# A change to a kernel

A Trainium2 kernel in Tile. Each change is traced through the code before it is run; then its result is given, and at the end why.

## The inputs

From the reference program:

~~~python
kernel_name = 'mk_adj_preln_d4_adj_128_a4db48'
~~~

The reference program's inputs, by name, type and shape:

~~~text
x: float32 [8, 2048, 128]
adj: int32 [2048, 2048]
L0_gnn_W: float32 [128, 128]
L0_gnn_a: float32 [1, 256]
L1_gnn_W: float32 [128, 128]
L1_gnn_a: float32 [256]
L3_gnn_W: float32 [128, 128]
L3_gnn_a: float32 [256, 1]
L3_gnn_node_weights: float32 [2048]
L3_gnn_node_bias: float32 [2048]
L3_gnn_ln_gamma: float32 [128]
L3_gnn_ln_beta: float32 [128]
~~~

## The kernel

This version passes the check below. Lines that stand in the diff are not repeated here, as marked.

~~~python
from contextlib import ExitStack
import concourse.bass as bass
import concourse.tile as tile
from concourse import mybir
# ... lines 5 to 13 stand in the diff
PSUM = bass.MemoryType.PSUM
P = 128
HEADS = 4
HD = 32
# ... lines 18 to 24 stand in the diff
                 node_w, node_b, gamma, beta, out):
# ... lines 26 to 56 stand in the diff
        nc.sync.dma_start(out=X[b], in_=x[b].rearrange("(n p) c -> p n c", p=P))
    load_x(0)
    def load(src, shape, name):
        t = const.tile(shape, F32, name=name)
        nc.scalar.dma_start(out=t, in_=src)
        return t
    w0_sb = load(w0, [P, C], "w0_sb")
    w1_sb = load(w1, [P, C], "w1_sb")
    w3_sb = load(w3, [P, C], "w3_sb")
    a0_sb = load(a0.rearrange("o (t p) -> p (o t)", p=P), [P, 2], "a0_sb")
    a1_sb = load(a1.rearrange("(t p) -> p t", p=P), [P, 2], "a1_sb")
# ... lines 68 to 369 stand in the diff
    import numpy as _np
    import concourse.bacc as _bacc
    from concourse.bass_utils import run_bass_kernel_spmd as _run
    nc = _bacc.Bacc("TRN2", target_bir_lowering=False, num_devices=1)
    arrays, args = {}, []
    for name in _INS:
        a = _np.ascontiguousarray(inputs[name])
        arrays[f"in_{name}_dram"] = a
        args.append(nc.dram_tensor(f"in_{name}_dram", a.shape, mybir.dt.from_np(a.dtype),
                                   kind="ExternalInput").ap())
    args.append(nc.dram_tensor("out_0_dram", inputs["x"].shape, F32, kind="ExternalOutput").ap())
    with tile.TileContext(nc) as tc:
        adj_preln_d4(tc, *args)
    r = _run(nc, [arrays], core_ids=[0])
    return r.results[0]["out_0_dram"]
~~~

## The check

Each version is built for the chip and then run in the instruction-level simulator with its race detector on. The run must end, and the outputs must be finite and agree with the reference within bounds. A version can fail by a data race, a semaphore race, a deadlock, NaN or inf, wrong values, a read of memory that it has not written, or a refusal by the build. The simulator fills memory that was never written with NaN and refuses most reads of bytes that still belong to an earlier tile. Tile gives a tile its slot at its first write; tiles of one tag take their slots in the order in which the code first writes them, while other ready work may be reordered; a deadlock over slots is found when the kernel is built. The race detector takes semaphore waits and drains, with what follows from them, as order. Queue order serves between TensorE's matmuls and transposes, except in the row-tile case below; on another engine it does not order a compute instruction's write after an earlier compute instruction's read, whatever the distance. It also counts as data races, when nothing orders them, two engines on one PSUM bank and 32-partition quadrant, reads included; two matmuls from different row tiles of one tiling mode into one bank and quadrant; and two Pool instructions in which different Q7 cores both read or both write the same 16 partitions, the cores being counted from each operand's start partition. A wait on an engine's compute instruction covers its earlier compute instructions. Most reads of SBUF or PSUM bytes last written under another tensor's name are refused, padding included.

## Change 1, to the kernel above

~~~diff
--- before.py
+++ after.py
@@ -5,9 +5,9 @@
 from concourse._compat import with_exitstack
 from concourse.masks import make_identity
 F32 = mybir.dt.float32
+F32R = mybir.dt.float32r
 BF16 = mybir.dt.bfloat16
 I32 = mybir.dt.int32
-I8 = mybir.dt.int8
 U8 = mybir.dt.uint8
 AF = mybir.ActivationFunctionType
 OP = mybir.AluOpType
@@ -18,7 +18,6 @@
 HE = HD + 1
 SLOPE = 0.2
 EPS = 1e-5
-FAR = 2.0**53
 L2_SHIFT = -64.0
 @with_exitstack
 def adj_preln_d4(ctx: ExitStack, tc: tile.TileContext, x, adj, w0, a0, w1, a1, w3, a3,
@@ -26,31 +25,35 @@
     nc = tc.nc
     B, N, C = x.shape
     NB = N // P
+    HB = NB // 2
     NG = NB // 4
-    assert B % 2 == 0 and C == P and N % 512 == 0 and HEADS * HD == C
+    CE = C + 1
+    assert B % 2 == 0 and C == P and N == 2048 and HEADS * HD == C
     const = ctx.enter_context(tc.tile_pool(name="const", bufs=1))
     stat = ctx.enter_context(tc.tile_pool(name="stat", bufs=2))
     big = ctx.enter_context(tc.tile_pool(name="big", bufs=2))
-    ps_acc = ctx.enter_context(tc.tile_pool(name="ps_acc", bufs=2, space=PSUM))
-    ps_mm = ctx.enter_context(tc.tile_pool(name="ps_mm", bufs=3, space=PSUM))
-    def acc_tile():
-        return ps_acc.tile([P, 512], F32, tag="acc", name="acc")
-    def mm_tile():
-        return ps_mm.tile([P, 2, 512], F32, tag="mm", name="mm")
-    def scores_tile():
+    psum = ctx.enter_context(tc.tile_pool(name="psum", bufs=1, space=PSUM))
+    ps = psum.tile([P, 8, 512], F32, name="ps")
+    SCORES = (6, 4, 2)
+    SUMS = ((5, 6, 7), (2, 1, 0))
+    turn = [0]
+    def score_banks():
+        turn[0] = (turn[0] + 1) % 3
+        return SCORES[turn[0]]
+    def z_tile():
         return big.tile([P, N], F32, tag="z", name="z", bufs=3)
-    def work_tile():
-        return big.tile([P, 1024], F32, tag="work", name="work", bufs=4)
+    def half_tile(name):
+        return big.tile([P, HB, C], F32, tag=name, name=name)
     ident = const.tile([P, P], F32, name="ident")
     make_identity(nc, ident)
     ident_h = const.tile([P, P], BF16, name="ident_h")
     nc.vector.tensor_copy(ident_h, ident)
     shift = const.tile([P, 1], F32, name="shift")
     nc.vector.memset(shift, L2_SHIFT)
-    one = const.tile([P, 1], F32, name="one")
-    nc.vector.memset(one, 1.0)
     neg_half = const.tile([P, NB], F32, name="neg_half")
     nc.vector.memset(neg_half, -0.5)
+    ones = const.tile([P, P], F32, name="ones")
+    nc.vector.memset(ones, 1.0)
     X = {}
     def load_x(b):
         X[b] = big.tile([P, NB, C], F32, tag="x", name="x")
@@ -68,302 +71,386 @@
     a3_sb = load(a3.rearrange("(t p) o -> p (t o)", p=P), [P, 2], "a3_sb")
     nw_sb = load(node_w.rearrange("(n p) -> p n", p=P), [P, NB], "nw_sb")
     nb_sb = load(node_b.rearrange("(n p) -> p n", p=P), [P, NB], "nb_sb")
+    gamma_col = load(gamma.rearrange("(p o) -> p o", o=1), [P, 1], "gamma_col")
+    beta_col = load(beta.rearrange("(p o) -> p o", o=1), [P, 1], "beta_col")
     gamma_sb = load(gamma.partition_broadcast(P), [P, C], "gamma_sb")
     beta_sb = load(beta.partition_broadcast(P), [P, C], "beta_sb")
     def transposed(src, name):
-        ps = mm_tile()
-        nc.tensor.transpose(ps[:, 0, :P], src, ident)
+        nc.tensor.transpose(ps[:, 6, :P], src, ident)
         t = const.tile([P, P], F32, name=name)
-        nc.vector.tensor_copy(t, ps[:, 0, :P])
+        nc.vector.tensor_copy(t, ps[:, 6, :P])
         return t
     def projected(w_io, w_oi, a_sb, name):
         rhs = const.tile([P, C + 2], F32, name=f"rhs{name}")
         nc.vector.tensor_copy(rhs[:, :C], w_io)
-        ps = mm_tile()
-        nc.tensor.matmul(ps[:, 0, :2], lhsT=w_oi, rhs=a_sb, start=True, stop=True)
-        nc.vector.tensor_copy(rhs[:, C:], ps[:, 0, :2])
-        return rhs, spread(rhs[:, C + 1:C + 2], name)
-    def spread(col, name):
-        t = const.tile([P, P], F32, name=f"spread{name}")
-        nc.vector.tensor_copy(t, col.to_broadcast([P, P]))
-        return t
-    rhs0, dst0 = projected(transposed(w0_sb, "w0_t"), w0_sb, a0_sb, "0")
-    rhs1, dst1 = projected(w1_sb, transposed(w1_sb, "w1_t"), a1_sb, "1")
-    dst3 = spread(a3_sb[:, 1:2], "3")
-    no_edge = const.tile([P, NB, N], I8, name="no_edge")
+        nc.tensor.matmul(ps[:, 6, :2], lhsT=w_oi, rhs=a_sb, start=True, stop=True)
+        nc.vector.tensor_copy(rhs[:, C:], ps[:, 6, :2])
+        return rhs
+    rhs0 = projected(transposed(w0_sb, "w0_t"), w0_sb, a0_sb, "0")
+    rhs1 = projected(w1_sb, transposed(w1_sb, "w1_t"), a1_sb, "1")
+    ga = const.tile([P, 4], F32, name="ga")
+    nc.vector.tensor_mul(ga[:, 0:2], a3_sb, gamma_col.to_broadcast([P, 2]))
+    nc.vector.tensor_mul(ga[:, 2:4], a3_sb, beta_col.to_broadcast([P, 2]))
+    rhs3 = projected(w3_sb, transposed(w3_sb, "w3_t"), ga[:, 0:2], "3")
+    nc.tensor.matmul(ps[:, 6, :4], lhsT=ones, rhs=ga, start=True, stop=True)
+    tot3 = const.tile([P, 4], F32, name="tot3")
+    nc.vector.tensor_copy(tot3, ps[:, 6, :4])
+    nw1_sb = const.tile([P, NB], F32, name="nw1_sb")
+    nc.vector.tensor_scalar(nw1_sb, nw_sb, 1.0, None, op0=OP.add)
+    beta2_sb = const.tile([P, C], F32, name="beta2_sb")
+    nc.vector.tensor_scalar(beta2_sb, beta_sb, 2.0, None, op0=OP.mult)
     edge_t = const.tile([P, NB, N], U8, name="edge_t")
     for i in range(NB):
         raw = big.tile([P, N], I32, tag="z", name="raw", bufs=3)
         nc.sync.dma_start(out=raw, in_=adj[i * P:(i + 1) * P, :])
-        nc.vector.tensor_scalar(no_edge[:, i, :], raw, 0.0, -1.0, op0=OP.is_le, op1=OP.mult)
-        edge = big.tile([P, N], BF16, tag="work", name="edge", bufs=4)
-        nc.scalar.activation(edge, no_edge[:, i, :], AF.Identity, bias=one)
-        for h in range(2):
-            ps = ps_mm.tile([P, NB // 2, P], BF16, tag="mm", name="mm_h")
-            for k in range(NB // 2):
-                j = h * (NB // 2) + k
-                nc.tensor.transpose(ps[:, k, :], edge[:, j * P:(j + 1) * P], ident_h)
-            nc.scalar.copy(edge_t[:, h * (NB // 2):(h + 1) * (NB // 2), i * P:(i + 1) * P], ps)
-    head_t = [const.tile([P, 2, 512], F32, name=f"head_t{pair}") for pair in range(2)]
-    for t in head_t:
-        nc.gpsimd.memset(t, 0.0)
-    def moments(block, name):
-        st = stat.tile([P, NB, 6], F32, tag="st", name=f"st{name}")
-        mv = stat.tile([P, NB, 2], F32, tag="mv", name=f"mv{name}")
-        for n in range(NB):
+        edge = big.tile([P, N], BF16, tag="hw", name="edge")
+        nc.vector.tensor_scalar(edge, raw, 0.0, None, op0=OP.is_gt)
+        lo = (i % 3) * 2
+        pv = ps[:, lo:lo + 2, :].rearrange("p b t -> p (b t)").bitcast(BF16)
+        pv = pv.rearrange("p (k t) -> p k t", t=P)
+        for k in range(NB):
+            nc.tensor.transpose(pv[:, k, :], edge[:, k * P:(k + 1) * P], ident_h)
+        nc.scalar.copy(edge_t[:, :, i * P:(i + 1) * P], pv)
+    hi_lo = const.tile([P, 2, N], F32R, name="hi_lo")
+    lo_hi = const.tile([P, 2, N], F32R, name="lo_hi")
+    hv = const.tile([P, NB, HEADS, HE], F32, name="hv")
+    nc.gpsimd.memset(hv[:, :, :, HD:HE], 1.0)
+    def moments_part(st, mv, block, n0, n1):
+        for n in range(n0, n1):
             nc.vector.bn_stats(out=st[:, n, :], in_=block(n))
             nc.vector.bn_aggr(out=mv[:, n, :], in_=st[:, n, :])
+    def moments_end(mv, name):
         var = stat.tile([P, NB], F32, tag="var", name=f"var{name}")
         nc.vector.tensor_scalar(var, mv[:, :, 1], EPS, None, op0=OP.add)
-        rstd = stat.tile([P, NB], F32, tag="rstd", name=f"rstd{name}")
+        rstd = stat.tile([P, NB], F32, tag=f"rstd{name}", name=f"rstd{name}")
         nc.gpsimd.tensor_tensor(out=rstd, in0=var, in1=neg_half, op=OP.pow)
-        nmr = stat.tile([P, NB], F32, tag="nmr", name=f"nmr{name}")
+        nmr = stat.tile([P, NB], F32, tag=f"nmr{name}", name=f"nmr{name}")
         nc.vector.scalar_tensor_tensor(nmr, mv[:, :, 0], -1.0, rstd, op0=OP.mult, op1=OP.mult)
         return rstd, nmr
-    def transpose_blocks(src, dst, half):
-        ps = mm_tile()
-        pv = ps.rearrange("p b (k t) -> p (b k) t", t=P)
-        for k in range(NB // 2):
-            nc.tensor.transpose(pv[:, k, :], src[:, k, :], ident)
-        nc.vector.tensor_copy(dst[:, half * (N // 2):(half + 1) * (N // 2)],
-                              ps.rearrange("p b t -> p (b t)"))
-    def prologue(b, layer):
-        xb = X[b]
-        rstd, nmr = moments(lambda n: xb[:, n, :], "x")
-        h_t = big.tile([P, N], F32, tag="h_t", name="h_t")
-        wh = big.tile([P, NB, HEADS * HE], F32, tag="wh", name="wh")
-        if layer == 2:
-            hv = wh.rearrange("p n (h e) -> p n h e", e=HE)
-            nc.vector.memset(hv[:, :, :, HD:HE], 1.0)
-        for half in range(2):
-            blocks = range(half * (NB // 2), (half + 1) * (NB // 2))
-            h = work_tile().rearrange("p (n c) -> p n c", c=C)
-            for k, n in enumerate(blocks):
-                nc.scalar.activation(h[:, k, :], xb[:, n, :], AF.Relu,
-                                     scale=rstd[:, n:n + 1], bias=nmr[:, n:n + 1])
-            if layer == 2:
-                nc.vector.tensor_copy(hv[:, blocks[0]:blocks[-1] + 1, :, :HD],
-                                      h.rearrange("p n (h d) -> p n h d", d=HD))
-            if layer == 3:
-                g = work_tile().rearrange("p (n c) -> p n c", c=C)
-                for k, n in enumerate(blocks):
-                    nc.vector.tensor_scalar(g[:, k, :], h[:, k, :], nw_sb[:, n:n + 1],
-                                            nb_sb[:, n:n + 1], op0=OP.mult, op1=OP.add)
-                nc.vector.tensor_add(h, g, h)
-            transpose_blocks(h, h_t, half)
-        if layer == 2:
-            return {"h_t": h_t, "hv": hv}
-        src = stat.tile([P, NB, 2], F32, tag="src", name="src")
-        rhs = {0: rhs0, 1: rhs1, 3: w3_sb}[layer]
-        width = rhs.shape[1]
-        for q in range(NG):
-            ps = mm_tile()
-            pv = ps.rearrange("p b (k c) -> p (b k) c", c=256)
-            for k in range(4):
-                n = q * 4 + k
-                nc.tensor.matmul(pv[:, k, :width], lhsT=h_t[:, n * P:(n + 1) * P], rhs=rhs,
-                                 start=True, stop=True)
-            nc.vector.tensor_copy(wh[:, q * 4:q * 4 + 4, :C], pv[:, :, :C])
-            if layer != 3:
-                nc.vector.tensor_copy(src[:, q * 4:q * 4 + 4, :], pv[:, :, C:C + 2])
-        if layer != 3:
-            return {"h_t": h_t, "wh": wh, "src": src, "dst": dst0 if layer == 0 else dst1}
-        rstd3, nmr3 = moments(lambda n: wh[:, n, :C], "h")
-        g_t = big.tile([P, N], F32, tag="h_t", name="g_t")
-        for half in range(2):
-            lo, hi = half * (NB // 2), (half + 1) * (NB // 2)
-            g = wh[:, lo:hi, :C]
-            for n in range(lo, hi):
-                nc.scalar.activation(wh[:, n, :C], wh[:, n, :C], AF.Identity,
-                                     scale=rstd3[:, n:n + 1], bias=nmr3[:, n:n + 1])
-            nc.vector.tensor_mul(g, g, gamma_sb[:, None, :].to_broadcast([P, NB // 2, C]))
-            nc.vector.tensor_add(g, g, beta_sb[:, None, :].to_broadcast([P, NB // 2, C]))
-            transpose_blocks(g, g_t, half)
-        ps = mm_tile()
-        pv = ps.rearrange("p b (k c) -> p (b k) c", c=32)
-        for n in range(NB):
-            nc.tensor.matmul(pv[:, n, :2], lhsT=g_t[:, n * P:(n + 1) * P], rhs=a3_sb,
-                             start=True, stop=True)
-        nc.vector.tensor_copy(src, pv[:, :NB, :2])
-        return {"h_t": g_t, "wh": wh, "src": src, "dst": dst3}
-    def elu_add(xs, o, work):
-        nc.vector.tensor_scalar(work, o, 0.0, None, op0=OP.min)
-        nc.scalar.activation(work, work, AF.Exp)
-        nc.vector.scalar_tensor_tensor(o, o, 0.0, work, op0=OP.max, op1=OP.add)
-        nc.vector.scalar_tensor_tensor(xs, o, -1.0, xs, op0=OP.add, op1=OP.add)
-    class Gat:
-        steps = NB
+    class Unit:
         def __init__(self, b, layer):
             self.b, self.layer = b, layer
-            self.p, self.pt = {}, {}
-        def start(self):
-            self.v = prologue(self.b, self.layer)
-        def front(self, i):
-            if i == 0:
-                self.sums = stat.tile([P, 2, NB], F32, tag="sums", name="sums")
-                self.dst = big.tile([P, N], F32, tag="dst", name="dst")
-                for q in range(N // 1024):
-                    ps = mm_tile()
-                    for k in range(2):
-                        lo = (q * 2 + k) * 512
-                        nc.tensor.matmul(ps[:, k, :], lhsT=self.v["dst"],
-                                         rhs=self.v["h_t"][:, lo:lo + 512], start=True, stop=True)
-                    nc.scalar.mul(self.dst[:, q * 1024:(q + 1) * 1024],
-                                  ps.rearrange("p b t -> p (b t)"), 1.0 / FAR)
-            z = scores_tile()
-            s1 = self.v["src"][:, i, 0:1]
-            top = stat.tile([P, 1], F32, tag="top", name="top", bufs=4)
-            nc.vector.tensor_tensor_reduce(out=z, in0=self.dst, in1=no_edge[:, i, :], scale=FAR,
-                                           scalar=-3.0e38, op0=OP.add, op1=OP.max, accum_out=top)
-            t = stat.tile([P, 4], F32, tag="t", name="t", bufs=4)
-            nc.vector.tensor_add(t[:, 0:1], top, s1)
-            nc.vector.scalar_tensor_tensor(t[:, 1:2], t[:, 0:1], SLOPE, t[:, 0:1],
-                                           op0=OP.mult, op1=OP.max)
-            nc.vector.tensor_sub(t[:, 2:3], s1, t[:, 1:2])
-            nc.vector.scalar_tensor_tensor(t[:, 3:4], s1, SLOPE, t[:, 1:2],
-                                           op0=OP.mult, op1=OP.subtract)
-            for half in range(2):
-                zh = z[:, half * (N // 2):(half + 1) * (N // 2)]
-                low = work_tile()
-                nc.scalar.activation(low, zh, AF.Exp, scale=SLOPE, bias=t[:, 3:4])
-                nc.scalar.activation(zh, zh, AF.Exp, bias=t[:, 2:3])
-                nc.vector.scalar_tensor_tensor(zh, zh, 1.0, low, op0=OP.mult, op1=OP.max,
-                                               accum_out=self.sums[:, half, i:i + 1])
-            self.p[i] = z
-        def turn(self, i):
-            z = self.p.pop(i)
-            tiles = []
-            for half in range(2):
-                ps = mm_tile()
-                pv = ps.rearrange("p b (k t) -> p (b k) t", t=P)
-                for k in range(NB // 2):
-                    lo = (half * (NB // 2) + k) * P
-                    nc.tensor.transpose(pv[:, k, :], z[:, lo:lo + P], ident)
-                pt = big.tile([P, NB // 2, P], F32, tag="pt", name="pt", bufs=4)
-                nc.scalar.copy(pt.rearrange("p k t -> p (k t)"), ps.rearrange("p b t -> p (b t)"))
-                tiles.append(pt)
-            self.pt[i] = tiles
-        def back(self, i):
-            k = i % 4
-            if k == 0:
-                self.acc = acc_tile().rearrange("p (k c) -> p k c", c=C)
-            for half, pt in enumerate(self.pt.pop(i)):
-                for m in range(NB // 2):
-                    j = half * (NB // 2) + m
-                    nc.tensor.matmul(self.acc[:, k, :], lhsT=pt[:, m, :],
-                                     rhs=self.v["wh"][:, j, :C],
-                                     start=(j == 0), stop=(j == NB - 1))
-            if k < 3:
-                return
-            lo = i - 3
-            xs = X[self.b][:, lo:lo + 4, :]
-            r = stat.tile([P, 4], F32, tag="r", name="r")
-            nc.vector.tensor_add(r, self.sums[:, 0, lo:lo + 4], self.sums[:, 1, lo:lo + 4])
-            nc.vector.reciprocal(r, r)
-            w = work_tile().rearrange("p (s k c) -> p s k c", s=2, c=C)
-            o = w[:, 0]
-            nc.vector.tensor_mul(o, self.acc, r[:, :, None].to_broadcast([P, 4, C]))
-            if self.layer == 1:
-                nc.vector.tensor_add(xs, xs, o)
-                return
-            if self.layer == 3:
-                nc.vector.tensor_add(o, o, self.v["wh"][:, lo:lo + 4, :C])
-            elu_add(xs, o, w[:, 1])
-            if self.layer == 3:
+        def begin(self, banks):
+            b, layer = self.b, self.layer
+            out = []
+            def first():
+                if b not in X:
+                    load_x(b)
+                self.xb = X[b]
+                self.st = stat.tile([P, NB, 6], F32, tag="st", name="stx")
+                self.mv = stat.tile([P, NB, 2], F32, tag="mv", name="mvx")
+            def stats(q):
+                moments_part(self.st, self.mv, lambda n: self.xb[:, n, :], q * 4, q * 4 + 4)
+            def end():
+                self.rstd, self.nmr = moments_end(self.mv, "x")
+                self.hw = [None, None]
+                if layer == 2:
+                    self.h_t = big.tile([P, N], F32R, tag="h_t", name="h_hi", bufs=1)
+                    self.l_t = big.tile([P, N], F32R, tag="wh", name="h_lo", bufs=1)
+                else:
+                    self.h_t = big.tile([P, N], F32, tag="h_t", name="h_t", bufs=1)
+                    self.y = big.tile([P, NB, CE], F32, tag="y", name="y")
+                    self.cr = stat.tile([P, 2, NB], F32, tag="cr", name="cr")
+            def rows(q):
+                half = q // 2
+                if q % 2 == 0:
+                    self.hw[half] = half_tile("hw")
+                for k in range(4):
+                    n = q * 4 + k
+                    h = self.hw[half][:, q % 2 * 4 + k, :]
+                    nc.scalar.activation(h, self.xb[:, n, :], AF.Relu,
+                                         scale=self.rstd[:, n:n + 1], bias=self.nmr[:, n:n + 1])
+            def scaled(q):
+                for k in range(4):
+                    n = q * 4 + k
+                    h = self.hw[q // 2][:, q % 2 * 4 + k, :]
+                    nc.vector.tensor_scalar(h, h, nw1_sb[:, n:n + 1], nb_sb[:, n:n + 1],
+                                            op0=OP.mult, op1=OP.add)
+            def kept(half):
+                nc.vector.tensor_copy(
+                    hv[:, half * HB:(half + 1) * HB, :, :HD],
+                    self.hw[half].rearrange("p n (h d) -> p n h d", d=HD))
+            def turned(half):
+                lo = banks()
+                pv = ps[:, lo:lo + 2, :]
+                pk = pv.rearrange("p b (k t) -> p (b k) t", t=P)
+                for k in range(HB):
+                    nc.tensor.transpose(pk[:, k, :], self.hw[half][:, k, :], ident)
+                flat = pv.rearrange("p b t -> p (b t)")
+                sl = slice(half * N // 2, (half + 1) * N // 2)
+                nc.scalar.copy(self.h_t[:, sl], flat)
+                if layer == 2:
+                    nc.vector.tensor_sub(self.l_t[:, sl], flat, self.h_t[:, sl].bitcast(F32))
+            def stacked():
+                hi, lo = self.h_t.bitcast(F32), self.l_t.bitcast(F32)
+                for head in range(HEADS):
+                    pair, at = head // 2, head % 2 * 64
+                    rows_ = slice(head * HD, (head + 1) * HD)
+                    for t, first_, second in ((hi_lo, hi, lo), (lo_hi, lo, hi)):
+                        tf = t.bitcast(F32)
+                        nc.sync.dma_start(out=tf[at:at + HD, pair, :], in_=first_[rows_, :])
+                        nc.sync.dma_start(out=tf[at + HD:at + 64, pair, :],
+                                          in_=second[rows_, :])
+            def project(q):
+                lo = banks()
+                pv = ps[:, lo:lo + 2, :].rearrange("p b (k c) -> p (b k) c", c=256)
+                rhs = {0: rhs0, 1: rhs1, 3: rhs3}[layer]
+                for k in range(4):
+                    n = q * 4 + k
+                    nc.tensor.matmul(pv[:, k, :C + 2], lhsT=self.h_t[:, n * P:(n + 1) * P],
+                                     rhs=rhs, start=True, stop=True)
+                sl = slice(q * 4, q * 4 + 4)
+                if layer == 3:
+                    if q == 0:
+                        self.wh = big.tile([P, NB, C], F32, tag="wh", name="wh", bufs=1)
+                        self.sraw = stat.tile([P, 2, NB], F32, tag="sraw", name="sraw")
+                    nc.scalar.copy(self.wh[:, sl, :], pv[:, :, :C])
+                    nc.vector.tensor_copy(self.sraw[:, :, sl],
+                                          pv[:, :, C:C + 2].rearrange("p k c -> p c k"))
+                    return
+                self.exps(pv[:, :, C], pv[:, :, C + 1], sl)
+                nc.vector.tensor_mul(self.y[:, sl, :C], pv[:, :, :C],
+                                     self.y[:, sl, C:CE].to_broadcast([P, 4, C]))
+            def norm_first():
+                self.st = stat.tile([P, NB, 6], F32, tag="st", name="sth")
+                self.mv = stat.tile([P, NB, 2], F32, tag="mv", name="mvh")
+            def norm_stats(q):
+                moments_part(self.st, self.mv, lambda n: self.wh[:, n, :], q * 4, q * 4 + 4)
+            def norm_end():
+                self.rstd3, self.nmr3 = rstd, nmr = moments_end(self.mv, "h")
+                s = stat.tile([P, 2, NB], F32, tag="s3", name="s3")
+                for k in range(2):
+                    nc.vector.tensor_scalar(s[:, k, :], nmr, tot3[:, k:k + 1],
+                                            tot3[:, 2 + k:3 + k], op0=OP.mult, op1=OP.add)
+                    nc.vector.tensor_mul(self.sraw[:, k, :], self.sraw[:, k, :], rstd)
+                nc.vector.tensor_add(s, s, self.sraw)
+                self.exps(s[:, 0, :], s[:, 1, :], slice(0, NB))
+            def normed(q):
+                for n in range(q * 4, q * 4 + 4):
+                    nc.scalar.activation(self.wh[:, n, :], self.wh[:, n, :], AF.Identity,
+                                         scale=self.rstd3[:, n:n + 1], bias=self.nmr3[:, n:n + 1])
+            def weighted(q):
+                sl = slice(q * 4, q * 4 + 4)
+                nc.vector.tensor_mul(self.y[:, sl, :C], self.wh[:, sl, :],
+                                     self.y[:, sl, C:CE].to_broadcast([P, 4, C]))
+            def spread(half):
+                if half == 0:
+                    self.r = big.tile([P, N], F32, tag="r", name="r")
+                lo = banks()
+                pv = ps[:, lo:lo + 2, :]
+                pk = pv.rearrange("p b (k t) -> p (b k) t", t=P)
+                for k in range(HB):
+                    n = half * HB + k
+                    nc.tensor.transpose(pk[:, k, :], self.cr[:, 1, n:n + 1].to_broadcast([P, P]),
+                                        ident)
+                nc.scalar.copy(self.r[:, half * N // 2:(half + 1) * N // 2],
+                               pv.rearrange("p b t -> p (b t)"))
+            def add(f, *a):
+                out.append(lambda: f(*a))
+            add(first)
+            for q in range(4):
+                add(stats, q)
+            add(end)
+            add(lambda: None)
+            for q in range(3):
+                add(rows, q)
+                if layer == 3:
+                    add(scaled, q)
+            if layer == 2:
+                add(kept, 0)
+            add(turned, 0)
+            add(rows, 3)
+            if layer == 3:
+                add(scaled, 3)
+            add(lambda: None)
+            if layer == 2:
+                add(kept, 1)
+            add(turned, 1)
+            if layer == 2:
+                add(stacked)
+                return out
+            for q in range(4):
+                add(project, q)
+            if layer == 3:
+                add(norm_first)
+                for q in range(4):
+                    add(norm_stats, q)
+                add(norm_end)
+                add(lambda: None)
+                for q in range(4):
+                    add(normed, q)
+                    if q:
+                        add(weighted, q - 1)
+                add(weighted, 3)
+            add(spread, 0)
+            add(spread, 1)
+            return out
+        def exps(self, s1, s2, sl):
+            nc.scalar.activation(self.y[:, sl, C], s2, AF.Exp, scale=SLOPE)
+            nc.scalar.activation(self.cr[:, 0, sl], s2, AF.Exp, scale=1.0 - SLOPE)
+            nc.scalar.activation(self.cr[:, 1, sl], s1, AF.Exp, scale=SLOPE - 1.0)
+    class Gat(Unit):
+        steps = NB
+        us = 4.0
+        def front(self, s):
+            half, jj = divmod(s, HB)
+            z = z_tile().rearrange("p (j t) -> p j t", j=2)
+            sl = slice(half * N // 2, (half + 1) * N // 2)
+            for j in range(2):
+                jb = jj * 2 + j
+                nc.vector.scalar_tensor_tensor(z[:, j, :], self.r[:, sl],
+                                               self.cr[:, 0, jb:jb + 1], edge_t[:, jb, sl],
+                                               op0=OP.max, op1=OP.mult)
+            self.z = getattr(self, "z", {})
+            self.z[s] = z
+        def back(self, s, later):
+            half, jj = divmod(s, HB)
+            z = self.z.pop(s)
+            for j in range(2):
+                jb = jj * 2 + j
+                for i in range(HB):
+                    k = i % 3
+                    nc.tensor.matmul(ps[:, SUMS[half][i // 3], k * CE:(k + 1) * CE],
+                                     lhsT=z[:, j, i * P:(i + 1) * P], rhs=self.y[:, jb, :],
+                                     start=(jb == 0 and k == 0), stop=(jb == NB - 1),
+                                     skip_group_check=True)
+            if jj == HB - 1:
+                self.out_first(half, later)
+        def out_first(self, half, later):
+            layer = self.layer
+            xs = X[self.b][:, half * HB:(half + 1) * HB, :]
+            r = stat.tile([P, HB], F32, tag="rs", name="rs")
+            a = half_tile("oa") if layer != 1 else None
+            e = half_tile("oe") if layer == 0 else None
+            for g in range(3):
+                i0, i1 = g * 3, min(g * 3 + 3, HB)
+                acc = ps[:, SUMS[half][g], :(i1 - i0) * CE].rearrange("p (k c) -> p k c", c=CE)
+                nc.vector.reciprocal(r[:, i0:i1], acc[:, :, C])
+                for i in range(i0, i1):
+                    o = acc[:, i - i0, :C]
+                    if layer == 1:
+                        nc.vector.scalar_tensor_tensor(xs[:, i, :], o, r[:, i:i + 1], xs[:, i, :],
+                                                       op0=OP.mult, op1=OP.add)
+                    elif layer == 0:
+                        nc.scalar.activation(e[:, i, :], o, AF.Exp, scale=r[:, i:i + 1])
+                        nc.scalar.activation(a[:, i, :], o, AF.Relu, scale=r[:, i:i + 1])
+                    else:
+                        nc.scalar.activation(a[:, i, :], o, AF.Copy, scale=r[:, i:i + 1])
+            if layer == 0:
+                later(8.0, lambda: self.out_elu(xs, a, e))
+            elif layer == 3:
+                later(6.0, lambda: self.out_norm(half, xs, a, later))
+        def out_norm(self, half, xs, a, later):
+            nc.vector.tensor_add(a, a, self.wh[:, half * HB:(half + 1) * HB, :])
+            nc.vector.tensor_mul(a, a, gamma_sb[:, None, :].to_broadcast([P, HB, C]))
+            nc.vector.tensor_add(a, a, beta2_sb[:, None, :].to_broadcast([P, HB, C]))
+            e = half_tile("oe")
+            nc.scalar.activation(e, a, AF.Exp)
+            nc.scalar.activation(a, a, AF.Relu)
+            def last():
+                self.out_elu(xs, a, e)
+                lo = half * HB * P
                 nc.sync.dma_start(
-                    out=out[self.b, lo * P:(lo + 4) * P, :].rearrange("(n p) c -> p n c", p=P),
+                    out=out[self.b, lo:lo + HB * P, :].rearrange("(n p) c -> p n c", p=P),
                     in_=xs)
-    class Heads:
-        per = NB // 2
-        steps = NG * 2 * per
-        def __init__(self, b, layer):
-            self.b, self.layer = b, layer
-            self.p = {}
-        def start(self):
-            self.v = prologue(self.b, self.layer)
-        def where(self, s):
-            return s // (2 * self.per), s // self.per % 2, s % self.per
+                if half == 1:
+                    del X[self.b]
+            later(6.0, last)
+        def out_elu(self, xs, a, e):
+            nc.vector.scalar_tensor_tensor(xs, e, 1.0, xs, op0=OP.min, op1=OP.add)
+            nc.vector.scalar_tensor_tensor(xs, a, -1.0, xs, op0=OP.add, op1=OP.add)
+    class Heads(Unit):
+        steps = NG * NB
+        us = 2.7
         def front(self, s):
-            g, pair, jj = self.where(s)
-            h_t = self.v["h_t"]
-            if jj == 0:
+            g, jb = divmod(s, NB)
+            z = z_tile().rearrange("p (h t) -> p h t", h=HEADS)
+            ts, js = slice(g * 512, (g + 1) * 512), slice(jb * P, (jb + 1) * P)
+            for pair in range(2):
+                lo = score_banks()
+                for rhs in (hi_lo, lo_hi):
+                    for h in range(2):
+                        rows = slice(h * 64, (h + 1) * 64)
+                        nc.tensor.matmul(ps[:, lo + h, :], lhsT=hi_lo[rows, pair, js],
+                                         rhs=rhs[rows, pair, ts],
+                                         start=rhs is hi_lo, stop=rhs is lo_hi)
+                nc.scalar.activation(z[:, pair * 2:pair * 2 + 2, :], ps[:, lo:lo + 2, :], AF.Exp,
+                                     bias=shift)
+            nc.vector.tensor_mul(z, z, edge_t[:, jb, None, ts].to_broadcast([P, HEADS, 512]))
+            self.z = getattr(self, "z", {})
+            self.z[s] = z
+        def back(self, s, later):
+            g, jb = divmod(s, NB)
+            z = self.z.pop(s)
+            for pair in range(2):
                 for h in range(2):
-                    rows = slice((pair * 2 + h) * HD, (pair * 2 + h + 1) * HD)
-                    nc.vector.tensor_copy(head_t[pair][rows, h, :],
-                                          h_t[rows, g * 512:(g + 1) * 512])
-            z = scores_tile().rearrange("p (j h t) -> p j h t", j=2, h=2)
-            for j in range(2):
-                lo = (jj * 2 + j) * P
-                ps = mm_tile()
-                for h in range(2):
-                    nc.tensor.matmul(ps[:, h, :], lhsT=h_t[:, lo:lo + P],
-                                     rhs=head_t[pair][:, h, :], start=True, stop=True)
-                nc.scalar.activation(z[:, j], ps, AF.Exp, bias=shift)
-            mask = edge_t[:, jj * 2:jj * 2 + 2, None, g * 512:(g + 1) * 512]
-            nc.vector.tensor_mul(z, z, mask.to_broadcast([P, 2, 2, 512]))
-            self.p[s] = z
-        def turn(self, s):
-            pass
-        def back(self, s):
-            g, pair, jj = self.where(s)
-            if jj == 0:
-                self.acc = acc_tile()
-            z = self.p.pop(s)
-            for j in range(2):
-                for h in range(2):
-                    nc.tensor.matmul(self.acc[h * 64:h * 64 + HE, :],
-                                     lhsT=self.v["hv"][:, jj * 2 + j, pair * 2 + h, :],
-                                     rhs=z[:, j, h, :],
-                                     start=(jj == 0 and j == 0),
-                                     stop=(jj == self.per - 1 and j == 1))
-            if jj < self.per - 1:
-                return
-            w = work_tile()
-            o_t = w[:, :512]
-            ps = mm_tile()
-            pv = ps.rearrange("p h (k e) -> p k h e", k=4)
-            for h in range(2):
-                rows = slice(h * 64, h * 64 + HE)
-                nc.vector.tensor_copy(o_t[rows, :], self.acc[rows, :])
-                for k in range(4):
-                    nc.tensor.transpose(pv[:, k, h, :HE], o_t[rows, k * P:(k + 1) * P],
-                                        ident[rows, rows])
+                    nc.tensor.matmul(ps[h * 64:h * 64 + HE, pair, :],
+                                     lhsT=hv[:, jb, pair * 2 + h, :], rhs=z[:, pair * 2 + h, :],
+                                     start=(jb == 0), stop=(jb == NB - 1))
+                if jb == NB - 1:
+                    o_t = big.tile([P, 512], F32, tag="o_t", name="o_t")
+                    nc.scalar.copy(o_t, ps[:, pair, :])
+                    later(2.6, lambda o_t=o_t, pair=pair: self.out(g, pair, o_t))
+        def out(self, g, pair, o_t):
+            lo = score_banks()
+            pv = ps[:, lo, :].rearrange("p (k e) -> p k e", k=4)
+            for k in range(4):
+                nc.tensor.transpose(pv[:, k, :], o_t[:, k * P:(k + 1) * P], ident)
+            pv = pv.rearrange("p k (h e) -> p k h e", h=2)
             r = stat.tile([P, 4, 2, 1], F32, tag="r2", name="r2")
             nc.vector.reciprocal(r, pv[:, :, :, HD:HE])
-            o = w[:, 512:768].rearrange("p (k h d) -> p k h d", k=4, h=2)
+            o = big.tile([P, 4, 2, HD], F32, tag="o", name="o")
             nc.vector.tensor_mul(o, pv[:, :, :, :HD], r.to_broadcast([P, 4, 2, HD]))
             xs = X[self.b][:, g * 4:g * 4 + 4, pair * 64:(pair + 1) * 64]
             nc.vector.tensor_add(xs, xs, o.rearrange("p k h d -> p k (h d)"))
-    units = []
-    for b in range(0, B, 2):
-        for layer in range(4):
-            for c in range(b, min(b + 2, B)):
-                units.append((Heads if layer == 2 else Gat)(c, layer))
-    steps = [(u, s) for u in units for s in range(u.steps)]
-    AHEAD_FRONT, AHEAD_TURN = 2, 1
-    started = 0
-    def start_unit(n):
-        nonlocal started
-        while started <= n and started < len(units):
-            u = units[started]
-            if u.b not in X:
-                load_x(u.b)
-            u.start()
-            started += 1
-    at = {id(u): n for n, u in enumerate(units)}
-    for n in range(-AHEAD_FRONT, len(steps)):
-        if n + AHEAD_FRONT < len(steps):
-            u, s = steps[n + AHEAD_FRONT]
-            start_unit(at[id(u)])
-            u.front(s)
-        if 0 <= n + AHEAD_TURN < len(steps):
-            u, s = steps[n + AHEAD_TURN]
-            u.turn(s)
-        if n >= 0:
-            u, s = steps[n]
-            u.back(s)
-            if s == 1:
-                start_unit(at[id(u)] + 1)
+    streams = [[(Heads if layer == 2 else Gat)(b, layer)
+                for b in range(k, B, 2) for layer in range(4)] for k in range(2)]
+    units = [streams[0][0]]
+    for n in range(len(streams[0])):
+        units += streams[0][n + 1:n + 2] + streams[1][n:n + 1]
+    waiting = []
+    def later(us, f):
+        waiting.append([us, f])
+    def pass_time(us):
+        for w in list(waiting):
+            w[0] -= us
+            if w[0] <= 0:
+                waiting.remove(w)
+                w[1]()
+    def flush():
+        while waiting:
+            waiting.pop(0)[1]()
+    AHEAD = 2
+    for piece in units[0].begin(lambda: 3):
+        piece()
+    for n, u in enumerate(units):
+        nxt = units[n + 1] if n + 1 < len(units) else None
+        overlaps = nxt is not None and nxt.b != u.b
+        pieces = []
+        if overlaps:
+            pieces = nxt.begin(score_banks if u.layer == 2 else (lambda: 3))
+        total, done = len(pieces), 0
+        room = u.steps - 4
+        if n == 0:
+            for s in range(AHEAD):
+                u.front(s)
+        for s in range(u.steps):
+            if s + AHEAD < u.steps:
+                u.front(s + AHEAD)
+            elif overlaps:
+                nxt.front(s + AHEAD - u.steps)
+            u.back(s, later)
+            while done < total and done < total * (s + 1) / room:
+                pieces[done]()
+                done += 1
+            pass_time(u.us)
+        if nxt is not None and not overlaps:
+            flush()
+            for piece in nxt.begin(score_banks if u.layer == 2 else (lambda: 3)):
+                piece()
+            for s in range(AHEAD):
+                nxt.front(s)
+    flush()
 _INS = ["x", "adj", "L0_gnn_W", "L0_gnn_a", "L1_gnn_W", "L1_gnn_a", "L3_gnn_W", "L3_gnn_a",
         "L3_gnn_node_weights", "L3_gnn_node_bias", "L3_gnn_ln_gamma", "L3_gnn_ln_beta"]
 def kernel(**inputs):
~~~

### Trace

1. The hunks, in order.
- Hunk 1 adds `F32R` and drops `I8`. Hunk 2 drops `FAR`.
- Hunk 3 replaces the pools `ps_acc` and `ps_mm` by one tile `ps` [P, 8, 512] over all eight banks. Banks are picked by `SCORES = (6, 4, 2)`, `SUMS = ((5, 6, 7), (2, 1, 0))` and `score_banks`. It adds `z_tile`, `half_tile` and `ones`.
- Hunk 4, setup: `rhs3`, `ga` and `tot3` go through bank 6, `edge_t` is built through a BF16 view of `ps`, and the constants `hi_lo`, `lo_hi` and `hv` are new.
- Hunk 4, `Unit.begin`: tags `h_t` (bufs=1), `wh` (bufs=1, used by both `l_t` and `self.wh`), `hw`, `y`, `r`, `cr`.
- Hunk 4, `Gat` accumulates in `SUMS` and defers its outputs with `later`. `Heads` scores in `SCORES` pairs and accumulates in banks 0 and 1.
- Hunk 4, a new driver with two staggered streams.

2. Does SBUF fit? Per partition, `const` holds `edge_t` 32768, `hi_lo` and `lo_hi` 32768, `hv` 8448 and small tiles of about 8030, which gives about 82016. `big` holds z 24576, x 16384, hw 8192, h_t 8192, wh 8192, y 16512, r 16384, oa 8192, oe 8192, o_t 4096 and o 2048, which gives 120960. `stat` holds about 2560. The total is about 205536 bytes, against the roughly 208 KiB (212992) that the Trainium skill's "SBUF — State Buffer" gives as usable. About 7 KiB is spare.

3. Mask setup. `lo = (i % 3) * 2` is 0, 2, 4, and 0 again at i = 15. Two banks hold 2048 bf16 values, that is 16 blocks of 128, and each transpose stays inside one bank. Banks 0 to 5 are thus fully written under the name `ps`, with words built from bf16 0 and 1, which are finite as fp32.

4. Does `nc.scalar.copy(o_t, ps[:, pair, :])` read unwritten bytes? `Heads.back` writes only partitions 0:33 and 64:97 of banks 0 and 1. The other partitions hold what step 3 or the `SUMS[1]` matmuls left, finite and under the same tensor name. `out` uses only columns `:HD` and `HD:HE` of each 64-wide half, so the leftovers never reach `xs`.

5. Row tiles in `Heads.front`. Rows 0:64 always go to bank `lo` (6, 4, 2) and rows 64:128 to `lo + 1` (7, 5, 3). No bank receives both row tiles of that mode.

6. Unit order. With streams A and B, `units` starts at A0. Then n=0 adds A1, B0; n=1 adds A2, B1; n=2 adds A3, B2; B3 follows later. A0 to A1 has the same `b` and is flushed. B0 to A2 and A3 to B2 have `overlaps` true, each with a `Gat` running and a `Heads` next.

7. Do the early fronts of a `Heads` unit touch a live accumulator? For a `Gat` unit at s = 14 and s = 15, `nxt.front(s + AHEAD - u.steps)` is issued before `u.back(s, later)`. Each `Heads.front` calls `score_banks()` twice, so there are four calls over a rotation of three, and `lo = 2` occurs at least once whatever `turn` holds. For B0 to A2, `turn` starts at 0 and the calls give 4, 2, 6, 4. Steps 8 to 15 are half 1, where row blocks i = 0..2 accumulate in `SUMS[1][0]` = bank 2, started at jb = 0. The score matmul with `start=rhs is hi_lo` overwrites all 512 columns of bank 2. `back(14)` and `back(15)` then add jb = 12..15 onto the scores, and the sums of jb = 0..11 are lost. If the kernel ran, those rows would be wrong.

8. Tag `wh`, one slot: who holds it during A3? A3's `project(0)`, issued during B1, first writes `self.wh`. Its readers include `nc.vector.tensor_add(a, a, self.wh[:, half * HB:(half + 1) * HB, :])` in `out_norm`. For half 1 this is queued by `later(6.0, ...)` from `out_first`, which runs at the end of `back(15)`. It needs `a`, written by `activation(a[:, i, :], o, AF.Copy, ...)` from banks 2, 1, 0 after all matmuls of `back(15)`. The slot is therefore freed only after A3's `back(15)`.

9. Who asks for that slot meanwhile? B2's `begin` pieces run within A3's first 12 steps (`room = u.steps - 4`). `end` declares `self.l_t = big.tile([P, N], F32R, tag="wh", name="h_lo", bufs=1)`, and its first write is `tensor_sub(self.l_t[:, sl], ...)` in `turned(0)`. That write has to wait for the release found in step 8. The wait alone is harmless if A3's remaining work can be moved ahead of it. For A2 the slot was empty, so the question arises only here.

10. Can A3's tail run ahead of `l_t`? The z tiles allow it, since A3's `front(15)` is written at s = 13, before B2's `front(0)`. Bank 2 does not allow it. The chain runs as follows.
- `l_t` feeds the DMAs in `stacked`, which write `hi_lo` and `lo_hi`.
- B2's `front(0)` and `front(1)` read those tiles, and by step 7 one of them writes `ps[:, 2, :]`, which the `AF.Exp` activation then reads.
- Both fronts are issued before A3's `back(15)`, which writes `ps[:, 2, k * CE:(k + 1) * CE]`. It is ordered after that score write and after the ScalarE read of the same bytes.
- `back(15)` feeds `out_first(1)`, then `out_norm(1)`, the last read of `self.wh`.
- That read releases the slot which `l_t` needs for its first write.

The chain returns to its start. No line breaks it: `flush()` runs only when `overlaps` is false, and `skip_group_check=True` names an accumulation-group check, not a data dependency. It holds for B = 2 and for any larger even B.

11. Other single-slot and two-slot tags. For `h_t`, a unit's readers (`turned`, `project`, `stacked`) all lie inside its own `begin`, before the next unit's first write. For `y`, `r` and `cr`, two slots serve the running unit and the next one. `hv` is rewritten by `kept` two units after the previous `Heads` finished. None of these adds a cycle.

12. Operand legality. `tensor_sub(self.l_t, flat, self.h_t.bitcast(F32))` has one PSUM input. GpSimd touches only `hv` and the stat tiles in SBUF. The DMAs in `stacked` use F32 views on both sides, which keeps them free of the cast that the Trainium skill's "DMA: Bandwidth & Descriptors" ties to a float32r destination. Whether F32R matmul operands filled through such a view are accepted, the Trainium skill does not say. The widest matmul output is 512 columns, one bank.

13. Weighing. The slot cycle of steps 8 to 10 follows from program order alone and holds on every schedule. A deadlock over slots is found when the kernel is built, before any value is computed. The overwritten accumulator of step 7 is equally certain but would show only in a run, so it ranks second. A refusal over the F32R handling is possible but rests on nothing printed. The forecast is a deadlock on the single `wh` slot between A3 and B2.

Verdict before the run: it deadlocks (chance of passing: 2 in 100).

### Result

The version deadlocked.

~~~text
DeadlockException: Deadlock detected!
Tile x_4257 (needed by I-4258, InstDMACopy from kernel.py::60) is waiting for a slot of tag 'x' (without tag= or offset=, a tile's tag is its name) of pool 'big' (bufs=2); all of that tag's slots are held by x_1116, x_81.
Tile h_lo_3903 (needed by I-4017, InstTensorTensor from kernel.py::183) is waiting for a slot of tag 'wh' of pool 'big' (bufs=1); all of that tag's slots are held by wh_3462.
If the tiles on a line above must be live at the same time, raise bufs= for their tag or give some of them another tag.
  line 468, in kernel: with tile.TileContext(nc) as tc:
~~~

## Trying a fix

Steps 7 to 10 found it: `h_lo_3903` is B2's `l_t`, `wh_3462` A3's `self.wh`. `x_4257`, the next batch's load, waits for `x_81` behind that cycle. The early `Heads` fronts must avoid bank 2, which breaks the cycle and saves the sums, in B0 to A2 too.

~~~diff
--- before.py
+++ after.py
@@ -368,5 +368,5 @@
             ts, js = slice(g * 512, (g + 1) * 512), slice(jb * P, (jb + 1) * P)
             for pair in range(2):
-                lo = score_banks()
+                lo = SCORES[pair] if s < AHEAD else score_banks()
                 for rhs in (hi_lo, lo_hi):
                     for h in range(2):
~~~

Fronts 0 and 1 now score in banks 6, 7 and 4, 5, while the running `Gat` sums in 2, 1, 0 and `turned` used 3, 4. A3's tail can thus finish and free `wh` before `l_t` is written; the fronts then follow. `x_81` frees in turn. No space is added, and row tiles keep even and odd banks. The float32r operands filled through F32 views, and numerics never yet run, are the remaining risk. Chance of passing: 77 in 100.

The patched version passed the check.

The pass confirms that keeping the first two `Heads` fronts off bank 2 ends the deadlock, and the values agree; it was not run on a chip. The patch cures the fault and adds no order beyond bank reuse: `front(1)` reuses the pairs of `front(0)`. `l_t` still waits for A3's tail, so that overlap stays given up. "must avoid bank 2" is too strong: issuing both fronts after `back(15)` would also avoid the clash.

## Why change 1 failed

The rule that decides it is Tile's: a slot returns only after its holder's last use, and overlapping accesses to one PSUM bank keep program order. A shared single slot is therefore safe only while the holder's last use depends on nothing that the waiting tile feeds. Fed work may stand earlier in the code, as both fronts still do in the patched version.

Before the change, tag `wh` had two slots and the sums had a pool of their own, `ps_acc`, which no score matmul could reach.

The second fault has its own rule: a matmul with `start` set overwrites the columns that it writes, whatever open sum they hold, here all 512 of the bank.

On a chip. The build stops while the instructions are being ordered, so no program exists and nothing reaches a chip.

The trace in hindsight. Steps 7 to 10 decided it, and they hold.

Step 12 is false in "GpSimd touches only `hv` and the stat tiles": the `pow` also reads `neg_half` from `const`. Step 11's "two units after the previous `Heads`" holds for A2 to B2 and for the same pair in later batches, but the `kept` that follows B2 comes four units after it. Step 11 left out tag `x`, which the message lists. Step 1 is false for `ga`: `tensor_mul` writes it in SBUF, and it only feeds the matmuls into bank 6. Its "defers its outputs with `later`" is false for layer 1, where `out_first` updates `xs` at once.

The patched version keeps the F32R views of step 12, so the builder and simulator accept them, and its tiles are those that step 2 counted. The wrong values of step 7 were never seen in a run, because the build stopped first; the patch removes the bank overlap that would cause them.

To carry over. When a change puts two different tiles on one `bufs=1` tag in a pipeline of overlapping units, find the holder's last read, deferred work included. Then check whether anything fed by the newcomer's first write is written earlier to a PSUM bank or buffer on which that read depends.
